# A change to a kernel

A Trainium2 kernel in raw Bass. Each change is traced through the code before it is run; then its result is given, and at the end why.

## The inputs

From the reference program:

~~~python
kernel_name = 'mk_seq_preln_d1_jaxref_r8_72a439'
_drawn_inputs = setup_inputs
def setup_inputs(seed: int=0):
    np.random.seed(seed)
    _w = jnp.asarray
    def _L0_attn_setup():
        import jax, jax.numpy as jnp
        import numpy as np
        B, N, D = (4, 512, 128)
        H, F = (16, 128)
        HD = D // H
        key = jax.random.key(seed)
        k1, k2, k3, k4, k5 = jax.random.split(key, 5)
        x = jax.random.normal(k1, (B, N, D), dtype=jnp.float32)
        W_qkv = jax.random.normal(k2, (3 * D, D), dtype=jnp.float32) * np.sqrt(2.0 / D)
        proj = jax.random.normal(k3, (H, HD, F), dtype=jnp.float32) / np.sqrt(HD)
        W_out = jax.random.normal(k4, (D, D), dtype=jnp.float32) * np.sqrt(2.0 / D)
        b_out = jnp.zeros((D,), dtype=jnp.float32)
        return {'x': x, 'W_qkv': W_qkv, 'proj': proj, 'W_out': W_out, 'b_out': b_out}
    _L0_attn_in = _L0_attn_setup()
    def _L0_ffn_setup():
        import jax, jax.numpy as jnp
        import numpy as np
        EMBED_DIM = 128
        HIDDEN_DIM = 512
        NUM_EXPERTS = 8
        TOP_K = 2
        key = jax.random.key(seed)
        ks = jax.random.split(key, 4)
        std1 = float(np.sqrt(2.0 / EMBED_DIM))
        std2 = float(np.sqrt(2.0 / HIDDEN_DIM))
        x = jax.random.normal(ks[0], (1, 256, EMBED_DIM), dtype=jnp.float32)
        w_router = jax.random.normal(ks[1], (EMBED_DIM, NUM_EXPERTS), dtype=jnp.float32) * 0.02
        w1 = jax.random.normal(ks[2], (NUM_EXPERTS, EMBED_DIM, HIDDEN_DIM), dtype=jnp.float32) * std1
        b1 = jnp.zeros((NUM_EXPERTS, HIDDEN_DIM), dtype=jnp.float32)
        w2 = jax.random.normal(ks[3], (NUM_EXPERTS, HIDDEN_DIM, EMBED_DIM), dtype=jnp.float32) * std2
        b2 = jnp.zeros((NUM_EXPERTS, EMBED_DIM), dtype=jnp.float32)
        return {'x': x, 'w_router': w_router, 'w1': w1, 'b1': b1, 'w2': w2, 'b2': b2}
    _L0_ffn_in = _L0_ffn_setup()
    _d = {'L0_attn_x': _L0_attn_in['x'], 'L0_attn_W_qkv': _L0_attn_in['W_qkv'], 'L0_attn_proj': _L0_attn_in['proj'], 'L0_attn_W_out': _L0_attn_in['W_out'], 'L0_attn_b_out': _L0_attn_in['b_out'], 'L0_ffn_w_router': _L0_ffn_in['w_router'], 'L0_ffn_w1': _L0_ffn_in['w1'], 'L0_ffn_b1': _L0_ffn_in['b1'], 'L0_ffn_w2': _L0_ffn_in['w2'], 'L0_ffn_b2': _L0_ffn_in['b2']}
    _x0 = _d['L0_attn_x']
    _d['L0_attn_x'] = jax.random.normal(jax.random.fold_in(jax.random.key(seed), 1), (8, 256, 128), dtype=_x0.dtype)
    del _x0
    return _d
def setup_inputs(seed=0):
    import zlib
    import numpy as np
    out = dict(_drawn_inputs(seed))
    spreads = {'L0_attn_b_out': (0.0, 0.1), 'L0_ffn_b1': (0.0, 0.377), 'L0_ffn_b2': (0.0, 0.378)}
    factors = {}
    for name, (base, spread) in spreads.items():
        noise = np.random.default_rng([zlib.crc32(name.encode()), seed]).standard_normal(out[name].shape)
        drawn = base * np.exp(spread * noise) if base else spread * noise
        out[name] = jnp.asarray(drawn.astype(out[name].dtype))
    for name, factor in factors.items():
        out[name] = (out[name] * factor).astype(out[name].dtype)
    return out
~~~

## The kernel

This version passes the check below. Parts that the changes do not touch are left out, as marked.

~~~python
import math
from contextlib import ExitStack
import concourse.bass as bass
from concourse import mybir
F32 = mybir.dt.float32
F32R = mybir.dt.float32r
BF16 = mybir.dt.bfloat16
U32 = mybir.dt.uint32
I32 = mybir.dt.int32
ALU = mybir.AluOpType
ACT = mybir.ActivationFunctionType
AX = mybir.AxisListType
P = 128
D = 128
B, N = 8, 256
T = B * N // P
TPB = N // P
H, HD, F = 16, 8, 128
G = 4
HG = H // G
KS = 97
U = 16
RING = 4
FR = 8
SLOT = 16
CH = 4
TC = T // CH
E, HID = 8, 512
C = HID // P
EPS = 1e-5
WARM_UP = 3
CONSTS = 5
RT = 4
NR = T // RT
ROW = 130
BT = 256
CAP = T * P + BT
NB = 23
EARLY = 5
NSMALL = 4
NBIG = NB - NSMALL - EARLY
ER = 3
TRASH = E * CAP
XG_ROWS = TRASH + BT
FAR = 1 << 20
XS = 6
WS = 4
YS = 4
GS = 3
MS = 4
GT = 512
TG = GT // P
NG = T // TG
CV = dict(expert=(0, E), base=(E, 2 * E), thr=(2 * E, 3 * E), one=(3 * E, 4 * E), full=(4 * E, 5 * E),
          following=(5 * E, 6 * E), half=(6 * E, 7 * E), blk=(7 * E, 7 * E + NB), blkrow=(7 * E + NB, 7 * E + 2 * NB))
CV_COLS = 7 * E + 2 * NB
def build(nc, x, wqkvT, proj3, woT, bout, wr, wcat, b1, b2, ident, upper, cvec, dest, xg, y2, out):
    with ExitStack() as ctx:
        def sb(name, shape, dt=F32):
            return ctx.enter_context(nc.sbuf_tensor(name, shape, dt))
        def ps(name, shape):
            return ctx.enter_context(nc.psum_tensor(name, shape, F32))
        def sem(name):
            return ctx.enter_context(nc.semaphore(name))
# ... lines 65 to 80 left out
        fill = sb("fill", [P, 2, ROW])
        half_neg = sb("half_neg", [P, TC])
        warm = sb("warm", [P, 1])
        x_all = sb("x_all", [P, T, D])
        stats = sb("stats", [P, T, 6])
        mv = sb("mv", [P, T, 2])
# ... lines 87 to 91 left out
        stack = sb("stack", [P, 2, G, 2, N], F32R)
        exps = sb("exps", [P, RING, 512])
        feats = sb("feats", [P, FR, 512])
        kvT = sb("kvT", [P, 2 * F])
        kv_z = sb("kv_z", [F, H, 2 * SLOT])
        atT = sb("atT", [P, 2 * N])
        rden = sb("rden", [P, TPB * H])
        attn = sb("attn", [P, TPB, D])
        attnT = sb("attnT", [D, N])
        stats2 = sb("stats2", [P, TPB, 6])
        mv2 = sb("mv2", [P, TPB, 2])
        rstd2 = sb("rstd2", [P, TPB])
        xn2 = sb("xn2", [P, 2, 2, RT, ROW])
        xn2T = sb("xn2T", [D, 2, N])
        lmax = sb("lmax", [P, T])
        ls = sb("ls", [P, T, E])
        lexp = sb("lexp", [P, T, E])
        lsum = sb("lsum", [P, T])
        top8 = sb("top8", [P, T, 8])
        etop = sb("etop", [P, T, 2])
        topi = sb("topi", [P, T, 8], U32)
        topf = sb("topf", [P, T, 2])
        chosen = sb("chosen", [P, T, 2, E])
        mask = sb("mask", [P, T, E], BF16)
        run = sb("run", [P, NR, E], BF16)
        part = sb("part", [P, E])
        rank_s = sb("rank_s", [P, RT, E])
        prod = sb("prod", [P, RT, 2, E])
        posf = sb("posf", [P, T, 2])
        posu = sb("posu", [P, T, 2], U32)
        nblk = sb("nblk", [P, E])
        nfloor = sb("nfloor", [P, E])
        odd = sb("odd", [P, E])
        odd_upto = sb("odd_upto", [P, E])
        small = sb("small", [P, E])
        small_upto = sb("small_upto", [P, E])
        big = sb("big", [P, E + 1])
        small_row = sb("small_row", [P, E + 1])
        taken_upto = sb("taken_upto", [P, E + 1])
        taken = sb("taken", [P, E + 1])
        from_row = sb("from_row", [P, E])
        first_row = sb("first_row", [P, 1])
# ... lines 134 to 141 left out
        endi = sb("endi", [P, E], I32)
# ... lines 143 to 149 left out
        def of_spare(n):
            given[0] += n
            assert given[0] <= 4 * HID
            return spare[:, given[0] - n:given[0]]
# ... lines 154 to 158 left out
        over = of_spare(E * E).rearrange("p (e j) -> p e j", e=E)
# ... lines 160 to 181 left out
        def gel_of(ring, k, a):
            return ring[k % GS][:, a, :].rearrange("p (c n) -> p c n", c=2)[:, :, 0:halves(k) * P]
        def cvec_of(name):
            return cv[:, CV[name][0]:CV[name][1]]
# ... lines 186 to 194 left out
        count_ps = [x_ps[:, 2 * T * E + E * i:2 * T * E + E * (i + 1)] for i in range(2)]
# ... lines 196 to 239 left out
        x1_done = sem("x1_done")
        l2_stats = sem("l2_stats")
        l2_mv = sem("l2_mv")
        l2_veps = sem("l2_veps")
        l2_rstd = sem("l2_rstd")
# ... lines 245 to 249 left out
        wlo_done = sem("wlo_done")
# ... lines 251 to 265 left out
        count_mm = sem("count_mm")
        counted = sem("counted")
        bias_set = sem("bias_set")
        list_done = sem("list_done")
        ends_done = sem("ends_done")
        fill_set = sem("fill_set")
        filled = sem("filled")
# ... lines 273 to 293 left out
        def xnT_bank(c):
            return x_ps if c % 2 == 0 else kv_ps
        def halves(k):
            return 1 if k >= NB - NSMALL else 2
        def outs(k):
            return sum(halves(i) for i in range(k))
        def sent_upto(s, k):
            return 16 * sum(halves(i) for i in range(s, k, YS))
        def tiles_of(r):
            return r * RT, (r + 1) * RT
        block = ctx.enter_context(nc.Block())
        @block.sync
        def _(sp):
# ... lines 307 to 317 left out
            def stack_batch(b):
                k = b % 2
                for g in range(G):
                    there = stack_first[g] if b == 0 else stack_in[k]
                    rows = slice(32 * g, 32 * g + 32)
                    for at, src in ((0, hi_v), (32, lo_v), (64, hi_v)):
                        sp.dma_start(st_f[at:at + 32, k, g, :, :], src[rows, :, b, :]).then_inc(there, 16)
            sp.dma_start(woT_s[:], woT).then_inc(consts_in, 16)
            sp.dma_start(bout_s[:], bout).then_inc(consts_in, 16)
# ... lines 327 to 331 left out
            sp.dma_start(dest_s[:], dest).then_inc(route_in, 16)
            sp.wait_ge(fill_set, 1)
            sp.dma_start(xg[TRASH:TRASH + BT, :].rearrange("(p j) w -> p j w", j=2), fill[:]).then_inc(filled, 16)
            sp.wait_ge(hi_done, 1)
            sp.wait_ge(lo_done, 1)
            stack_batch(0)
            stack_batch(1)
            for b in range(2, B):
# ... lines 340 to 342 left out
                stack_batch(b)
                sp.wait_ge(wlo_done, 2 * (b - 1))
                sp.dma_start(w_raw[:, b % 2, :, :], wcat[b]).then_inc(w_in[b % 2], 16)
            sp.wait_ge(feat_mm, B * U)
            sp.wait_ge(list_done, 2)
            sp.wait_ge(wlo_done, 2 * E)
            sp.wait_ge(vz_done, 2 * B)
            def w1_of(k):
                s = k % WS
                if k >= WS:
                    sp.wait_ge(hid_mm, C * (k - WS + 1))
                    sp.wait_ge(gelu_done, C * (k - WS + 1))
                e = sp.value_load(ei[0:1, k:k + 1], min_val=0, max_val=E - 1)
                sp.dma_start(w1_slot_f[s], w1_f[:, bass.ds(e, 1), :, :]).then_inc(w1_in[s], 16)
            def rows_of(k):
                s = k % XS
                if k >= XS:
                    sp.wait_ge(xT_mm, k - XS + 1)
                    sp.wait_ge(tag_done, k - XS + 1)
                row = sp.value_load(rowi[0:1, k:k + 1], min_val=0, max_val=TRASH)
                sp.dma_start(xgs[:, s, 0:halves(k), :],
                             xg[bass.ds(row, halves(k) * P), :].rearrange("(j p) w -> p j w", p=P)
                             ).then_inc(xg_in[s], 16)
            for k in range(WS):
                w1_of(k)
            for r in range(ER):
                sp.wait_ge(sent[r], 32 * RT)
            for k in range(EARLY):
                rows_of(k)
            sp.wait_ge(ends_done, 1)
            for e in range(E):
                row = sp.value_load(endi[0:1, e:e + 1], min_val=0, max_val=TRASH)
                sp.dma_start(xg[bass.ds(row, BT), :].rearrange("(p j) w -> p j w", j=2), fill[:]).then_inc(filled, 16)
            w1_of(WS)
            sp.wait_ge(list_done, 4)
            for r in range(ER, NR):
                sp.wait_ge(sent[r], 32 * RT)
            sp.wait_ge(filled, 16 * (E + 1))
            rows_of(EARLY)
            for k in range(WS + 1, NB):
# ... lines 383 to 397 left out
        def _(pool):
            pool.memset(half_neg[:], -0.5).then_inc(pool_set, 1)
            pool.memset(fill[:], 0.0).then_inc(pool_set, 1)
            pool.wait_ge(pool_set, 2)
            pool.memset(proj_st[96:97, :].bitcast(F32), 1.0).then_inc(ones_set, 1)
            pool.wait_ge(ones_set, 1)
            pool.memset(fill[:].bitcast(U32)[:, :, D], FAR).then_inc(fill_set, 1)
            pool.wait_ge(fill_set, 1)
            for c in range(CH):
                ts = slice(c * TC, (c + 1) * TC)
                pool.wait_ge(ln_mv, TC * (c + 1))
                pool.tensor_scalar(rstd[:, ts], mv[:, ts, 1], EPS, None, ALU.add).then_inc(ln_veps, 1)
                pool.wait_ge(ln_veps, c + 1)
                pool.tensor_tensor(rstd[:, ts], rstd[:, ts], half_neg[:], ALU.pow).then_inc(ln_rstd, 1)
            pool.wait_ge(ln_rstd, CH)
            for k in range(2):
# ... lines 414 to 422 left out
            def v_z_of(b):
                pool.wait_ge(v_done, b // 2 + 1)
                if b >= 2:
                    pool.wait_ge(feat_used, b * U - (2 * U - 8))
                dst = v_z[:, b % 2, :, :, :].rearrange("p j (s l h) c -> p l (j s) h c", s=2, l=2)
                for l in range(2):
                    pool.tensor_copy(dst[:, l, :, :, SLOT * l:SLOT * l + HD], v_src[:, b, l]).then_inc(vz_done, 1)
            def rstd2_of(b):
                pool.wait_ge(l2_mv, 2 * b + 2)
                pool.tensor_scalar(rstd2[:], mv2[:, :, 1], EPS, None, ALU.add).then_inc(l2_veps, 1)
                pool.wait_ge(l2_veps, b + 1)
                pool.tensor_tensor(rstd2[:], rstd2[:], half_neg[:, 0:TPB], ALU.pow).then_inc(l2_rstd, 1)
            def dest_of(b):
                k, at = b // 2 % 2, TPB * (b % 2)
                if b >= 4:
                    pool.wait_ge(sent[b // 2 - 2], 32 * RT)
                for c in range(2):
                    pool.tensor_copy(xn2_u[:, k, c, at:at + TPB, D], dest_s[:, c, b * TPB:(b + 1) * TPB]).then_inc(dest_set, 1)
            def norm_of(b):
                rstd2_of(b)
                pool.wait_ge(l2_rstd, b + 1)
                k, at = b // 2 % 2, TPB * (b % 2)
                if b >= 4:
                    pool.wait_ge(xn2T_ps, b - 3)
                    pool.wait_ge(xn2_twice, b - 3)
                    pool.wait_ge(sent[b // 2 - 2], 32 * RT)
                for j in range(TPB):
                    t = b * TPB + j
                    pool.tensor_scalar(xn2[:, k, 0, at + j, 0:D], x_all[:, t, :], mv2[:, j, 0:1], rstd2[:, j:j + 1],
                                       ALU.subtract, ALU.mult).then_inc(l2_xn, 1)
                dest_of(b)
            def w_lo_of(e):
                pool.wait_ge(whi_done, 2 * e + 2)
                pool.tensor_tensor(w1[:, e, 1, :], w_raw[:, e % 2, 0, :], w1_f[:, e, 0, :],
                                   ALU.subtract).then_inc(wlo_done, 1)
                pool.tensor_tensor(w2[:, e, :, 1, :], w_raw[:, e % 2, 1, :].rearrange("p (c d) -> p c d", d=D),
                                   w2[:, e, :, 0, :].bitcast(F32), ALU.subtract).then_inc(wlo_done, 1)
            def send(r, c, lo=0, hi=RT):
                t0, t1 = tiles_of(r)
                pool.wait_ge(gates_done, r + 1)
                pool.wait_ge(pos_done, r + 1)
                pool.wait_ge(dest_set, 4 * (r + 1))
                if c:
                    pool.wait_ge(xn2_twice, 2 * (r + 1))
                else:
                    pool.wait_ge(l2_xn, t1)
                for t in range(t0 + lo, t0 + hi):
                    pool.indirect_dma_start(out=xg, out_offset=bass.IndirectOffsetOnAxis(posu[:, t, c:c + 1], 0),
                                            in_=xn2[:, r % 2, c, t - t0, :], in_offset=None, bounds_check=XG_ROWS - 1,
                                            oob_is_err=False).then_inc(sent[r], 16)
            v_z_of(0)
            for b in range(B):
# ... lines 475 to 486 left out
                if b == 5:
                    send(0, 0)
                    send(0, 1)
                if b == 6:
                    w_lo_of(5)
                    w_lo_of(6)
                    send(1, 0)
                if b == 7:
                    w_lo_of(7)
                    send(1, 1)
            rstd2_of(B - 2)
            dest_of(B - 2)
            send(NR - 2, 0)
            send(NR - 2, 1, 0, RT - 1)
            rstd2_of(B - 1)
            dest_of(B - 1)
            send(NR - 2, 1, RT - 1, RT)
            send(NR - 1, 0)
            send(NR - 1, 1)
            for k in range(NB):
                s = k % YS
                pool.wait_ge(tag_done, k + 1)
                for j in range(halves(k)):
                    pool.wait_ge(yout_done, outs(k) + j + 1)
                    pool.indirect_dma_start(out=y2, out_offset=bass.IndirectOffsetOnAxis(tag_u[:, k % MS, j, 0:1], 0),
                                            in_=y_out[s][:, j, :], in_offset=None, bounds_check=2 * T * P - 1,
                                            oob_is_err=False).then_inc(y_sent[s], 16)
        @block.vector
        def _(dve):
            def stats_of(c):
                for t in range(c * TC, (c + 1) * TC):
                    dve.bn_stats(stats[:, t, :], x_all[:, t, :]).then_inc(ln_stats, 1)
                dve.wait_ge(ln_stats, (c + 1) * TC)
                for t in range(c * TC, (c + 1) * TC):
                    dve.bn_aggr(mv[:, t, :], stats[:, t, :]).then_inc(ln_mv, 1)
            def norm_of(c):
                dve.wait_ge(ln_rstd, c + 1)
                if c >= 2:
                    dve.wait_ge(xnT_ps, c - 1)
                for j in range(TC):
                    t = c * TC + j
                    dve.tensor_scalar(xn[:, c % 2, j, :], x_all[:, t, :], mv[:, t, 0:1], rstd[:, t:t + 1],
                                      ALU.subtract, ALU.mult).then_inc(ln_xn, 1)
            def lo_of(c):
                dve.wait_ge(hi_done, c + 1)
                cs = slice(c * TC * P, (c + 1) * TC * P)
                dve.tensor_tensor(qk_lo[:, :, cs], feat_ps[:, 2 * (c % 2):2 * (c % 2) + 2, :],
                                  qk_hi[:, :, cs].bitcast(F32), ALU.subtract).then_inc(lo_done, 1)
# ... lines 535 to 554 left out
                              ALU.subtract).then_inc(proj_split, 1)
            lo_of(2)
            lo_of(3)
            dve.wait_ge(route_in, 3 * 16)
            dve.tensor_copy(upper_b[:], upper_s[:]).then_inc(ones_done, 1)
            by_head = mix_ps[:].rearrange("p (t c) -> p t c", c=SLOT)
            def l2_stats_of(b):
                dve.wait_ge(x1_done, b + 1)
                for j in range(TPB):
                    dve.bn_stats(stats2[:, j, :], x_all[:, b * TPB + j, :]).then_inc(l2_stats, 1)
            def l2_mv_of(b):
                dve.wait_ge(l2_stats, b * 2 + 2)
                for j in range(TPB):
                    dve.bn_aggr(mv2[:, j, :], stats2[:, j, :]).then_inc(l2_mv, 1)
            def den_of(b):
                dve.wait_ge(atok_ps, b + 1)
                dve.tensor_scalar(rden[:], by_head[:, :, HD], 1e-8, None, ALU.add).then_inc(den_done, 1)
            def rden_of(b):
                dve.wait_ge(den_done, b + 1)
                dve.reciprocal(rden[:], rden[:]).then_inc(rden_done, 1)
            def attn_of(b):
                dve.wait_ge(rden_done, b + 1)
                dve.tensor_tensor(attn[:].rearrange("p j (h d) -> p (j h) d", d=HD), by_head[:, :, 0:HD],
                                  rden[:].rearrange("p (t o) -> p t o", o=1).to_broadcast((P, TPB * H, HD)),
                                  ALU.mult).then_inc(attn_done, 1)
            def x1_of(b):
                dve.wait_ge(y_mm, b + 1)
                dve.tensor_tensor(x_b[:, b, :], mix_ps[:, 0:TPB * D], x_b[:, b, :], ALU.add).then_inc(x1_done, 1)
            steps = 0
            def link(ins):
                nonlocal steps
                steps += 1
                ins.then_inc(route, 1)
            def linked():
                dve.wait_ge(route, steps)
            def over_experts(a, n):
                return a.rearrange("p (t o) -> p t o", o=1).to_broadcast((P, n, E))
            def lmax_of(r):
                t0, t1 = tiles_of(r)
                dve.wait_ge(logit_mm, (r + 1) * RT // TPB)
                link(dve.tensor_reduce(lmax[:, t0:t1], logit_ps[:, t0:t1, :], AX.X, ALU.max))
            def shift_of(r):
                t0, t1 = tiles_of(r)
                linked()
                dve.tensor_tensor(ls[:, t0:t1, :], logit_ps[:, t0:t1, :], over_experts(lmax[:, t0:t1], RT),
                                  ALU.subtract).then_inc(shifted, 1)
            def top_of(r):
                t0, t1 = tiles_of(r)
                dve.wait_ge(shifted, r + 1)
                for t in range(t0, t1):
                    ins = dve.max(top8[:, t, :], ls[:, t, :])
                ins.then_inc(topped, 1)
            def top_index_of(r):
                t0, t1 = tiles_of(r)
                dve.wait_ge(topped, r + 1)
                for t in range(t0, t1):
                    ins = dve.max_index(topi[:, t, :], top8[:, t, :], ls[:, t, :])
                link(ins)
            def topf_of(r):
                t0, t1 = tiles_of(r)
                linked()
                link(dve.tensor_copy(topf[:, t0:t1, :], topi[:, t0:t1, 0:2]))
            def chosen_of(r):
                t0, t1 = tiles_of(r)
                linked()
                en = cvec_of("expert").rearrange("p (o e) -> p o e", o=1).to_broadcast((P, 2 * RT, E))
                tf = topf[:, t0:t1, :].rearrange("p t (c o) -> p (t c) o", o=1).to_broadcast((P, 2 * RT, E))
                link(dve.tensor_tensor(chosen[:, t0:t1].rearrange("p t c e -> p (t c) e"), en, tf, ALU.is_equal))
            def mask_of(r):
                t0, t1 = tiles_of(r)
                linked()
                dve.tensor_tensor(mask[:, t0:t1, :], chosen[:, t0:t1, 0, :], chosen[:, t0:t1, 1, :],
                                  ALU.add).then_inc(mask_done, 1)
            def run_of(r):
                t0, t1 = tiles_of(r)
                dve.wait_ge(mask_done, r + 1)
                by_e = mask[:, t0:t1, :].rearrange("p t e -> p e t")
                link(dve.tensor_reduce(part[:], by_e, AX.X, ALU.add))
                linked()
                if r == 0:
                    dve.tensor_copy(run[:, 0, :], part[:]).then_inc(run_done, 1)
                else:
                    dve.wait_ge(run_done, r)
                    dve.tensor_tensor(run[:, r, :], run[:, r - 1, :], part[:], ALU.add).then_inc(run_done, 1)
            def rank_of(r):
                t0, t1 = tiles_of(r)
                dve.wait_ge(rank_mm, r + 1)
                base = cvec_of("base").rearrange("p (o e) -> p o e", o=1).to_broadcast((P, RT, E))
                dve.tensor_tensor(rank_s[:], rank_ps[:, t0:t1, :], base, ALU.add).then_inc(rank_done, 1)
            def prod_of(r):
                t0, t1 = tiles_of(r)
                dve.wait_ge(rank_done, r + 1)
                rank = rank_s[:].rearrange("p t (o e) -> p t o e", o=1).to_broadcast((P, RT, 2, E))
                link(dve.tensor_tensor(prod[:], chosen[:, t0:t1], rank, ALU.mult))
            def pos_of(r):
                t0, t1 = tiles_of(r)
                linked()
                link(dve.tensor_reduce(posf[:, t0:t1, :], prod[:], AX.X, ALU.add))
            def posu_of(r):
                t0, t1 = tiles_of(r)
                linked()
                dve.tensor_copy(posu[:, t0:t1, :], posf[:, t0:t1, :]).then_inc(pos_done, 1)
            def lsum_of(r):
                t0, t1 = tiles_of(r)
                dve.wait_ge(lexp_done, 2 * r + 2)
                link(dve.tensor_reduce(lsum[:, t0:t1], lexp[:, t0:t1, :], AX.X, ALU.add))
            def rsum_of(r):
                t0, t1 = tiles_of(r)
                linked()
                link(dve.reciprocal(lsum[:, t0:t1], lsum[:, t0:t1]))
            def gates_of(r):
                t0, t1 = tiles_of(r)
                linked()
                if r >= 2:
                    dve.wait_ge(sent[r - 2], 32 * RT)
                rs = lsum[:, t0:t1].rearrange("p (t o) -> p t o", o=1).to_broadcast((P, RT, 2))
                dve.tensor_tensor(xn2[:, r % 2, :, :, D + 1].rearrange("p c t -> p t c"), etop[:, t0:t1, :], rs, ALU.mult).then_inc(gates_done, 1)
            def norm2_of(b):
                dve.wait_ge(l2_rstd, b + 1)
                k, at = b // 2 % 2, TPB * (b % 2)
                dve.wait_ge(xn2T_ps, b - 3)
                dve.wait_ge(xn2_twice, b - 3)
                dve.wait_ge(sent[b // 2 - 2], 32 * RT)
                for j in range(TPB):
                    t = b * TPB + j
                    dve.tensor_scalar(xn2[:, k, 0, at + j, 0:D], x_all[:, t, :], mv2[:, j, 0:1], rstd2[:, j:j + 1],
                                      ALU.subtract, ALU.mult).then_inc(l2_xn, 1)
            def stops(upto_e, n):
                return upto_e.rearrange("p (o e) -> p o e", o=1).to_broadcast((P, n, E))
            def numbers(n):
                return cvec_of("blk")[:, 0:n].rearrange("p (k o) -> p k o", o=1).to_broadcast((P, n, E))
            def compared(out, cnt, name, op):
                over_e = cnt.rearrange("p (e o) -> p e o", o=1).to_broadcast((P, E, E))
                steps_e = cvec_of(name).rearrange("p (o j) -> p o j", o=1).to_broadcast((P, E, E))
                return dve.tensor_tensor(out, over_e, steps_e, op)
            def early_blocks():
                n = EARLY
                dve.wait_ge(count_mm, 1)
                compared(over, count_ps[0], "full", ALU.is_ge).then_inc(counted, 1)
                dve.wait_ge(counted, 1)
                link(dve.tensor_reduce(nblk[:], over, AX.X, ALU.add))
                linked()
                link(dve.tensor_tensor_scan(upto[:], cvec_of("one"), nblk[:], 0.0, ALU.mult, ALU.add))
                linked()
                link(dve.tensor_tensor(past[:, 0:n, :], stops(upto[:], n), numbers(n), ALU.is_le))
                link(dve.scalar_tensor_tensor(out=from_row[:], in0=upto[:], scalar=-float(BT),
                                              in1=cvec_of("following"), op0=ALU.mult, op1=ALU.add))
                linked()
                link(dve.tensor_reduce(eblk[:, 0:n], past[:, 0:n, :], AX.X, ALU.add))
                link(dve.tensor_tensor(pastn[:, 0:n, :], past[:, 0:n, :], stops(from_row[:], n), ALU.mult))
                linked()
                dve.tensor_scalar(ei[:, 0:n], eblk[:, 0:n], float(E - 1), None, ALU.min).then_inc(list_done, 1)
                link(dve.tensor_reduce(first[:, 0:n], pastn[:, 0:n, :], AX.X, ALU.max))
                linked()
                link(dve.scalar_tensor_tensor(out=rowf[:, 0:n], in0=first[:, 0:n], scalar=0.0,
                                              in1=cvec_of("blkrow")[:, 0:n], op0=ALU.max, op1=ALU.add))
                linked()
                dve.tensor_scalar(rowi[:, 0:n], rowf[:, 0:n], float(TRASH), None, ALU.min).then_inc(list_done, 1)
                link(dve.tensor_scalar(taken_upto[:, 1:E + 1], upto[:], float(EARLY), None, ALU.min))
                linked()
                dve.wait_ge(taken_set, 1)
                dve.tensor_tensor(taken[:, 0:E], taken_upto[:, 1:E + 1], taken_upto[:, 0:E],
                                  ALU.subtract).then_inc(taken_set, 1)
            def last_blocks():
                n, m, at = NB - EARLY, NBIG, EARLY
                cnt = count_ps[1]
                dve.wait_ge(count_mm, 2)
                compared(over, cnt, "thr", ALU.is_gt).then_inc(counted, 1)
                compared(over_half, cnt, "half", ALU.is_gt).then_inc(counted, 1)
                dve.tensor_tensor(endi[:], cnt, cvec_of("base"), ALU.add).then_inc(ends_done, 1)
                dve.wait_ge(counted, 3)
                dve.wait_ge(taken_set, 2)
                link(dve.tensor_reduce(nblk[:], over, AX.X, ALU.add))
# ... lines 728 to 756 left out
                link(dve.tensor_tensor(pastn[:, 0:m, :], past[:, 0:m, :], stops(from_row[:], m), ALU.mult))
                dve.tensor_scalar(ei[:, at:NB], eblk[:, 0:n], float(E - 1), None, ALU.min).then_inc(list_done, 1)
                linked()
                link(dve.tensor_reduce(first[:, 0:n], pastn[:, 0:n, :], AX.X, ALU.max))
# ... lines 761 to 764 left out
                linked()
                dve.tensor_scalar(rowi[:, at:NB], rowf[:, 0:n], float(TRASH), None, ALU.min).then_inc(list_done, 1)
            def biases_of(full):
                n = EARLY if full else NB - EARLY
                at = 0 if full else EARLY
                dve.wait_ge(list_done, 2 if full else 4)
                mine = eblk[:, 0:n].rearrange("p (k o) -> p k o", o=1).to_broadcast((P, n, E))
                each = cvec_of("expert").rearrange("p (o e) -> p o e", o=1).to_broadcast((P, n, E))
                link(dve.tensor_tensor(is_e[:, 0:n, :], each, mine, ALU.is_equal))
                linked()
                for c in range(C):
                    b1_c = b1_s[:, :, c].rearrange("p (o e) -> p o e", o=1).to_broadcast((P, n, E))
                    link(dve.tensor_tensor(b1_e[:, 0:n, c, :], is_e[:, 0:n, :], b1_c, ALU.mult))
                linked()
                dve.tensor_reduce(b1_blk[:, at:at + n, :], b1_e[:, 0:n, :, :], AX.X, ALU.add).then_inc(bias_set, 1)
            before = {13: lmax_of, 14: shift_of, 15: top_of}
            behind = {0: top_index_of, 1: topf_of, 2: chosen_of, 3: mask_of, 4: run_of, 5: lsum_of, 6: rsum_of,
                      9: rank_of, 10: prod_of, 11: pos_of, 12: posu_of, 13: gates_of}
            for b in range(B):
                for u in range(U):
# ... lines 785 to 804 left out
                    if b >= 1 and u == 15:
                        if b == 1:
                            dve.wait_ge(xb_done, 1)
                        x1_of(b - 1)
            r = NR - 2
            top_index_of(r)
            l2_stats_of(B - 2)
            topf_of(r)
            l2_mv_of(B - 2)
            chosen_of(r)
            mask_of(r)
            run_of(r)
            lsum_of(r)
            rsum_of(r)
            gates_of(r)
            dve.wait_ge(count_mm, 1)
            rank_of(r)
            prod_of(r)
            pos_of(r)
            posu_of(r)
            norm2_of(B - 2)
            den_of(B - 1)
            rden_of(B - 1)
            attn_of(B - 1)
            dve.wait_ge(wlo_done, 2 * E)
            early_blocks()
            x1_of(B - 1)
            l2_stats_of(B - 1)
            l2_mv_of(B - 1)
            biases_of(True)
            norm2_of(B - 1)
            r = NR - 1
            lmax_of(r)
            shift_of(r)
            top_of(r)
            top_index_of(r)
            topf_of(r)
            chosen_of(r)
            mask_of(r)
            run_of(r)
            dve.wait_ge(count_mm, 2)
            rank_of(r)
            prod_of(r)
# ... lines 848 to 853 left out
            def x_lo_of(k):
                dve.wait_ge(xhi_done, k + 1)
                if k >= WS:
                    dve.wait_ge(hid_mm, C * (k - WS + 1))
                w = halves(k) * P
                dve.tensor_tensor(x_lo[k % WS][:, 0:w], xT_ps[k % 2][:, 0:w], x_hi[k % WS][:, 0:w].bitcast(F32),
                                  ALU.subtract).then_inc(xlo_done, 1)
            def gel_hi_of(k):
                dve.wait_ge(gelu_done, C * k + 2)
                if k >= GS:
                    dve.wait_ge(down_mm, k - GS + 1)
                dve.tensor_copy(gel_of(gel_hi, k, 0), gel_of(gel, k, 0)).then_inc(ghi_dve, 1)
            def gel_lo_of(k, a):
                if a:
                    dve.wait_ge(ghi_act, k + 1)
                else:
                    dve.wait_ge(ghi_dve, k + 1)
                dve.tensor_tensor(gel_of(gel_lo, k, a), gel_of(gel, k, a), gel_of(gel_hi, k, a).bitcast(F32),
                                  ALU.subtract).then_inc(glo_done, 1)
            def tag_of(k):
                dve.wait_ge(xg_in[k % XS], 16 * (k // XS + 1))
                if k >= MS:
                    dve.wait_ge(y_sent[(k - MS) % YS], sent_upto((k - MS) % YS, k - MS + 1))
                dve.tensor_copy(tag[:, k % MS, 0:halves(k), :], xgs[:, k % XS, 0:halves(k), D:ROW]).then_inc(tag_done, 1)
            def y_of(k):
                s = k % YS
                dve.wait_ge(ysum_done, outs(k + 1))
                if k >= YS:
                    dve.wait_ge(y_sent[s], sent_upto(s, k))
                for j in range(halves(k)):
                    dve.scalar_tensor_tensor(out=y_out[s][:, j, :], in0=y_ps[k % 2][:, j, D:2 * D],
                                             scalar=tag[:, k % MS, j, 1:2], in1=y_sum[s][:, j, :],
                                             op0=ALU.mult, op1=ALU.add).then_inc(yout_done, 1)
# ... lines 887 to 915 left out
        def _(act):
            def xnT_of(c):
                act.wait_ge(xnT_ps, c + 1)
                if c >= 2:
                    act.wait_ge(v_mm, c - 1)
                act.copy(xnT[:, c % 2, :], xnT_bank(c)[:]).then_inc(xnT_sb, 1)
            def hi_of(c):
                act.wait_ge(qk_mm, c + 1)
                act.copy(qk_hi[:, :, c * TC * P:(c + 1) * TC * P],
                         feat_ps[:, 2 * (c % 2):2 * (c % 2) + 2, :]).then_inc(hi_done, 1)
            def v_of(c):
                act.wait_ge(v_mm, c + 1)
                act.copy(v_all[:, c * TC:(c + 1) * TC, :],
                         mix_ps[:].rearrange("p (t d) -> p t d", d=D)).then_inc(v_done, 1)
# ... lines 930 to 941 left out
            def atT_of(b):
                act.wait_ge(feat_used, b * U + U)
                act.copy(atT[:], at_ps[:]).then_inc(atT_sb, 1)
            def attnT_of(b):
                act.wait_ge(attnT_ps, b + 1)
                act.copy(attnT[:], at_ps[:, 0:N]).then_inc(attnT_sb, 1)
            def xn2T_of(b):
                act.wait_ge(xn2T_ps, b + 1)
                if b >= 2:
                    act.wait_ge(logit_mm, b - 1)
                act.copy(xn2T[:, b % 2, :], at_ps[:, N:2 * N]).then_inc(xn2T_sb, 1)
            def xn2_twice_of(b):
                k, at = b // 2 % 2, TPB * (b % 2)
                act.wait_ge(l2_xn, 2 * b + 2)
                if b >= 4:
                    act.wait_ge(sent[b // 2 - 2], 32 * RT)
                act.copy(xn2[:, k, 1, at:at + TPB, 0:D], xn2[:, k, 0, at:at + TPB, 0:D]).then_inc(xn2_twice, 1)
            def lexp_of(r):
                t0, t1 = tiles_of(r)
                act.wait_ge(shifted, r + 1)
                act.activation(lexp[:, t0:t1, :], ls[:, t0:t1, :], ACT.Exp).then_inc(lexp_done, 1)
                act.wait_ge(topped, r + 1)
                act.activation(etop[:, t0:t1, :], top8[:, t0:t1, 0:2], ACT.Exp).then_inc(lexp_done, 1)
            act.wait_ge(pool_set, 6)
            for b in range(B):
                k = b % 2
                for u in range(U):
# ... lines 969 to 989 left out
                    if b >= 1 and u == 12:
                        attnT_of(b - 1)
                    if u == 13:
                        act.wait_ge(kvz_ps, b + 1)
                        src = kv_ps[:, 2 * F:4 * F].rearrange("p (s h l c) -> p l s h c", s=2, h=HG, l=2)
                        dst = kv_z[:].rearrange("p (s l h) c -> p l s h c", s=2, l=2)
                        for l in range(2):
                            cp = act.copy(dst[:, l, :, :, SLOT * l:SLOT * l + SLOT], src[:, l])
                        cp.then_inc(kvz_sb, 1)
                    if b in (4, 6) and u == 3:
                        lexp_of((b - 4) // 2)
            lexp_of(NR - 2)
            atT_of(B - 1)
            xn2T_of(B - 2)
            xn2_twice_of(B - 2)
            attnT_of(B - 1)
            xn2T_of(B - 1)
            xn2_twice_of(B - 1)
            lexp_of(NR - 1)
            act.activation(warm[:], half_neg[:, 0:1], ACT.Gelu_apprx_tanh)
            def x_hi_of(k):
                act.wait_ge(xT_mm, k + 1)
                if k >= WS:
                    act.wait_ge(hid_mm, C * (k - WS + 1))
                w = halves(k) * P
                act.copy(x_hi[k % WS][:, 0:w], xT_ps[k % 2][:, 0:w]).then_inc(xhi_done, 1)
            def y_hi_of(k):
                s = k % YS
                act.wait_ge(down_mm, k + 1)
                act.wait_ge(tag_done, k + 1)
                if k >= YS:
                    act.wait_ge(yout_done, outs(k - YS + 1))
                for j in range(halves(k)):
                    act.activation(y_sum[s][:, j, :], y_ps[k % 2][:, j, 0:D], ACT.Copy,
                                   scale=tag[:, k % MS, j, 1:2]).then_inc(ysum_done, 1)
# ... lines 1025 to 1050 left out
        def _(pe):
# ... lines 1052 to 1055 left out
            def xnT_of(c):
                pe.wait_ge(ln_xn, TC * (c + 1))
                if c >= 2:
                    pe.wait_ge(xnT_sb, c - 1)
                for j in range(TC):
                    mm = pe.transpose(xnT_bank(c)[:, j * P:(j + 1) * P], xn[:, c % 2, j, :], ident_s[:])
                mm.then_inc(xnT_ps, 1)
            def qk_of(c):
                pe.wait_ge(xnT_sb, c + 1)
                if c >= 2:
                    pe.wait_ge(lo_done, c - 1)
                for s in range(2):
                    mm = pe.matmul(feat_ps[:, 2 * (c % 2) + s, :], wqkvT_s[:, s * D:(s + 1) * D], xnT[:, c % 2, :],
                                   start=True, stop=True)
                mm.then_inc(qk_mm, 1)
            def v_of(c):
                if c:
                    pe.wait_ge(v_done, c)
                for j in range(TC):
                    mm = pe.matmul(mix_ps[:, j * D:(j + 1) * D], xnT[:, c % 2, j * P:(j + 1) * P],
                                   wqkvT_s[:, 2 * D:3 * D], start=True, stop=True)
                mm.then_inc(v_mm, 1)
            def keep_busy(n):
                for _ in range(n):
                    pe.matmul(at_ps[:, 0:3 * D], wqkvT_s[:, 0:P], wqkvT_s[:], start=True, stop=True)
# ... lines 1081 to 1093 left out
            def feature(k, u):
                bank = u % RING
                if u < 8:
                    g, j = u // 2, u % 2
                    mm = pe.matmul(feat_ps[:, bank, :], stack[0:KS, k, g, 1, j * P:(j + 1) * P],
                                   proj_st[:, g * 512:(g + 1) * 512], start=True, stop=True)
                else:
                    for h in (2 * (u - 8), 2 * (u - 8) + 1):
                        mm = pe.matmul(feat_ps[:, bank, (h % 2) * N:(h % 2 + 1) * N],
                                       proj_st[:, h * F:(h + 1) * F], stack[0:KS, k, h // HG, 0, :],
                                       start=True, stop=True)
                mm.then_inc(feat_mm, 1)
            def kv_round(k, u):
                g, j = u // 2, u % 2
                for h in range(HG):
                    mm = pe.matmul(kv_ps[32 * h:32 * h + 32, (g // 2) * F:(g // 2 + 1) * F],
                                   v_z[:, k, j, HG * g + h, :], feats[:, u, h * F:(h + 1) * F],
                                   start=(g % 2 == 0 and j == 0), stop=(g % 2 == 1 and j == 1))
                mm.then_inc(feat_used, 1)
            def attn_round(g):
                for h in range(HG):
                    mm = pe.matmul(at_ps[32 * h:32 * h + 32, (g // 2) * N:(g // 2 + 1) * N],
                                   kv_z[:, HG * g + h, :], feats[:, 2 * g + h // 2, (h % 2) * N:(h % 2 + 1) * N],
                                   start=(g % 2 == 0), stop=(g % 2 == 1))
                mm.then_inc(feat_used, 2)
            def atok_of(b):
                pe.wait_ge(atT_sb, b + 1)
                for j in range(TPB):
                    for s in range(2):
                        mm = pe.transpose(mix_ps[:, (2 * j + s) * P:(2 * j + s + 1) * P],
                                          atT[:, s * N + j * P:s * N + (j + 1) * P], ident_s[:])
                mm.then_inc(atok_ps, 1)
            def attnT_of(b):
                pe.wait_ge(attn_done, b + 1)
                for j in range(TPB):
                    mm = pe.transpose(at_ps[:, j * P:(j + 1) * P], attn[:, j, :], ident_s[:])
                mm.then_inc(attnT_ps, 1)
            def y_of(b):
                pe.wait_ge(attnT_sb, b + 1)
                for j in range(TPB):
                    mm = pe.matmul(mix_ps[:, j * D:(j + 1) * D], attnT[:, j * P:(j + 1) * P], woT_s[:],
                                   start=True, stop=True)
                mm.then_inc(y_mm, 1)
            def xn2T_of(b):
                pe.wait_ge(l2_xn, b * 2 + 2)
                pe.wait_ge(atT_sb, b + 2 if b < B - 1 else B)
                for j in range(TPB):
                    mm = pe.transpose(at_ps[:, N + j * P:N + (j + 1) * P], xn2[:, b // 2 % 2, 0, TPB * (b % 2) + j, 0:D],
                                      ident_s[:])
                mm.then_inc(xn2T_ps, 1)
            def logits_of(b):
                pe.wait_ge(xn2T_sb, b + 1)
                for j in range(TPB):
                    mm = pe.matmul(logit_ps[:, b * TPB + j, :], xn2T[:, b % 2, j * P:(j + 1) * P], wr_s[:],
                                   start=True, stop=True)
                mm.then_inc(logit_mm, 1)
            def ranks_of(r):
                t0, t1 = tiles_of(r)
                pe.wait_ge(mask_done, r + 1)
                pe.matmul(rank_ps[:, t0:t1, :], upper_b[:], mask[:, t0:t1, :], start=True, stop=False)
                if r:
                    pe.wait_ge(run_done, r)
                    earlier = run[:, r - 1, :].rearrange("p (o e) -> p o e", o=1).to_broadcast((P, RT, E))
                    pe.matmul(rank_ps[:, t0:t1, :], ones_b[:], earlier, start=False, stop=False)
                for s in range(1, RT):
                    mm = pe.matmul(rank_ps[:, t0 + s:t1, :], ones_b[:], mask[:, t0:t1 - s, :], start=False,
                                   stop=(s == RT - 1))
                mm.then_inc(rank_mm, 1)
            for b in range(B):
# ... lines 1163 to 1165 left out
                for u in range(U):
# ... lines 1167 to 1187 left out
                    if b >= 1 and u == 7:
                        if b >= 2:
                            pe.wait_ge(x1_done, b - 1)
                        atok_of(b - 1)
                    if b >= 2 and u == (8 if b % 2 else 10):
# ... lines 1193 to 1208 left out
                    if b >= 1 and u == 14:
                        if b == 1:
                            pe.wait_ge(consts_in, 16 * CONSTS)
                        y_of(b - 1)
                    if u == 15:
                        pe.wait_ge(kvz_sb, b + 1)
                        attn_round(0)
            pe.wait_ge(feat_done, B * U)
            for g in (1, 2, 3):
                attn_round(g)
            def counts_of(r, i):
                pe.wait_ge(run_done, r + 1)
                pe.matmul(count_ps[i], ones_b[:], run[:, r, :], start=True, stop=True).then_inc(count_mm, 1)
            ranks_of(NR - 2)
            counts_of(NR - 2, 0)
            pe.wait_ge(x1_done, B - 1)
            atok_of(B - 1)
            xn2T_of(B - 2)
            pe.wait_ge(rank_done, NR - 1)
            pe.wait_ge(counted, 1)
            logits_of(B - 2)
            pe.wait_ge(xn2T_sb, B - 1)
            attnT_of(B - 1)
            y_of(B - 1)
            xn2T_of(B - 1)
            logits_of(B - 1)
            ranks_of(NR - 1)
            counts_of(NR - 1, 1)
            pe.wait_ge(rank_done, NR)
            pe.wait_ge(counted, 3)
            pe.wait_ge(ends_done, 1)
            pe.wait_ge(x1_done, B)
            def x_of(k):
                s = k % XS
                pe.wait_ge(xg_in[s], 16 * (k // XS + 1))
                if k >= 2:
                    pe.wait_ge(xlo_done, k - 1)
                for j in range(halves(k)):
                    mm = pe.transpose(xT_ps[k % 2][:, j * P:(j + 1) * P], xgs[:, s, j, 0:D], ident_s[:])
                mm.then_inc(xT_mm, 1)
# ... lines 1249 to 1302 left out
_OUT = (B, N, D)
def kernel(L0_attn_x, L0_attn_W_qkv, L0_attn_proj, L0_attn_W_out, L0_attn_b_out, L0_ffn_w_router,
# ... lines 1305 to 1315 left out
    for name, row in (("expert", np.arange(E)), ("base", CAP * np.arange(E)), ("thr", BT * np.arange(E)),
                      ("one", np.ones(E)), ("half", BT * np.arange(E) + P), ("full", BT * (np.arange(E) + 1)), ("following", CAP * (np.arange(E) + 1)), ("blk", np.arange(NB)), ("blkrow", BT * np.arange(NB))):
# ... lines 1318 to 1321 left out
    arrays = {
# ... lines 1323 to 1326 left out
        "bout": np.tile(np.asarray(L0_attn_b_out).reshape(1, D), (P, 1)),
# ... lines 1328 to 1338 left out
    args = [nc.dram_tensor(k, v.shape, mybir.dt.from_np(v.dtype), kind="ExternalInput").ap() for k, v in arrays.items()]
    out = nc.dram_tensor("out", (T * P, D), F32, kind="ExternalOutput").ap()
    y2 = nc.dram_tensor("y2", (2 * T * P, D), F32, kind="Internal").ap()
    xg = nc.dram_tensor("xg", (XG_ROWS, ROW), F32, kind="Internal").ap()
# ... lines 1343 to 1346 left out
~~~

## The check

Each version is built for the chip and then run in the instruction-level simulator with its race detector on. The run must end, and the outputs must be finite and agree with the reference within bounds. A version can fail by a data race, a semaphore race, a deadlock, NaN or inf, wrong values, a read of memory that it has not written, or a refusal by the build. The simulator fills memory that was never written with NaN and refuses most reads of bytes that still belong to an earlier tile.

## Change 1, to the kernel above

~~~diff
--- before.py
+++ after.py
@@ -121,6 +121,7 @@
         posu = sb("posu", [P, T, 2], U32)
         nblk = sb("nblk", [P, E])
         nfloor = sb("nfloor", [P, E])
+        early_n = sb("early_n", [P, E])
         odd = sb("odd", [P, E])
         odd_upto = sb("odd_upto", [P, E])
         small = sb("small", [P, E])
@@ -370,7 +371,7 @@
             for k in range(EARLY):
                 rows_of(k)
             sp.wait_ge(ends_done, 1)
-            for e in range(E):
+            for e in range(E // 2, E):
                 row = sp.value_load(endi[0:1, e:e + 1], min_val=0, max_val=TRASH)
                 sp.dma_start(xg[bass.ds(row, BT), :].rearrange("(p j) w -> p j w", j=2), fill[:]).then_inc(filled, 16)
             w1_of(WS)
@@ -496,11 +497,11 @@
                     send(1, 1)
             rstd2_of(B - 2)
             dest_of(B - 2)
-            send(NR - 2, 0)
-            send(NR - 2, 1, 0, RT - 1)
+            send(NR - 2, 0, 0, 2)
             rstd2_of(B - 1)
             dest_of(B - 1)
-            send(NR - 2, 1, RT - 1, RT)
+            send(NR - 2, 0, 2, RT)
+            send(NR - 2, 1)
             send(NR - 1, 0)
             send(NR - 1, 1)
             for k in range(NB):
@@ -689,9 +690,9 @@
                 return dve.tensor_tensor(out, over_e, steps_e, op)
             def early_blocks():
                 n = EARLY
-                dve.wait_ge(count_mm, 1)
-                compared(over, count_ps[0], "full", ALU.is_ge).then_inc(counted, 1)
                 dve.wait_ge(counted, 1)
+                link(compared(over, early_n[:], "full", ALU.is_ge))
+                linked()
                 link(dve.tensor_reduce(nblk[:], over, AX.X, ALU.add))
                 linked()
                 link(dve.tensor_tensor_scan(upto[:], cvec_of("one"), nblk[:], 0.0, ALU.mult, ALU.add))
@@ -814,25 +815,26 @@
             chosen_of(r)
             mask_of(r)
             run_of(r)
+            den_of(B - 1)
             lsum_of(r)
+            rden_of(B - 1)
             rsum_of(r)
+            attn_of(B - 1)
             gates_of(r)
             dve.wait_ge(count_mm, 1)
+            dve.tensor_copy(early_n[:], count_ps[0]).then_inc(counted, 1)
             rank_of(r)
             prod_of(r)
             pos_of(r)
             posu_of(r)
-            norm2_of(B - 2)
-            den_of(B - 1)
-            rden_of(B - 1)
-            attn_of(B - 1)
-            dve.wait_ge(wlo_done, 2 * E)
-            early_blocks()
             x1_of(B - 1)
             l2_stats_of(B - 1)
             l2_mv_of(B - 1)
+            norm2_of(B - 2)
+            norm2_of(B - 1)
+            dve.wait_ge(wlo_done, 2 * E)
+            early_blocks()
             biases_of(True)
-            norm2_of(B - 1)
             r = NR - 1
             lmax_of(r)
             shift_of(r)
@@ -1000,13 +1002,18 @@
                         lexp_of((b - 4) // 2)
             lexp_of(NR - 2)
             atT_of(B - 1)
+            attnT_of(B - 1)
             xn2T_of(B - 2)
             xn2_twice_of(B - 2)
-            attnT_of(B - 1)
             xn2T_of(B - 1)
             xn2_twice_of(B - 1)
             lexp_of(NR - 1)
             act.activation(warm[:], half_neg[:, 0:1], ACT.Gelu_apprx_tanh)
+            act.wait_ge(fill_set, 1)
+            act.wait_ge(ends_done, 1)
+            for e in range(E // 2):
+                row = act.value_load(endi[0:1, e:e + 1], min_val=0, max_val=TRASH)
+                act.dma_start(xg[bass.ds(row, BT), :].rearrange("(p j) w -> p j w", j=2), fill[:]).then_inc(filled, 16)
             def x_hi_of(k):
                 act.wait_ge(xT_mm, k + 1)
                 if k >= WS:
@@ -1219,17 +1226,17 @@
             def counts_of(r, i):
                 pe.wait_ge(run_done, r + 1)
                 pe.matmul(count_ps[i], ones_b[:], run[:, r, :], start=True, stop=True).then_inc(count_mm, 1)
+            pe.wait_ge(x1_done, B - 1)
+            atok_of(B - 1)
             ranks_of(NR - 2)
             counts_of(NR - 2, 0)
-            pe.wait_ge(x1_done, B - 1)
-            atok_of(B - 1)
+            attnT_of(B - 1)
+            y_of(B - 1)
             xn2T_of(B - 2)
             pe.wait_ge(rank_done, NR - 1)
             pe.wait_ge(counted, 1)
             logits_of(B - 2)
             pe.wait_ge(xn2T_sb, B - 1)
-            attnT_of(B - 1)
-            y_of(B - 1)
             xn2T_of(B - 1)
             logits_of(B - 1)
             ranks_of(NR - 1)
~~~

### Trace

1. Hunks in order.
 - Adds `early_n` [P, E] in SBUF, 32 bytes per partition.
 - sp: the fill loop covers experts 4..7; it touches `endi`, `fill`, `xg`, `filled`.
 - pool: `send(NR-2, 0)` is cut into tiles 0..1 and 2..3 around `rstd2_of(B-1)` and `dest_of(B-1)`; `send(NR-2, 1)` is whole and later.
 - dve `early_blocks`: compares `early_n` instead of `count_ps[0]`, linked on `route`.
 - dve tail: `den_of`, `rden_of`, `attn_of` of batch 7 move up; a copy from `count_ps[0]` to `early_n` increments `counted`; `x1_of`, `l2_stats_of`, `l2_mv_of` of batch 7 now precede `norm2_of(B-2)`; `norm2_of(B-1)` precedes `early_blocks`.
 - act: `attnT_of(B-1)` moves before `xn2T_of(B-2)`; fills of experts 0..3 are added.
 - pe: `atok_of(B-1)` precedes `ranks_of(NR-2)`; `attnT_of` and `y_of` of batch 7 precede `xn2T_of(B-2)`.

2. `early_n`: who writes it before the read? `dve.tensor_copy(early_n[:], count_ps[0]).then_inc(counted, 1)` runs after `wait_ge(count_mm, 1)`, and `early_blocks` begins with `dve.wait_ge(counted, 1)`. VectorE may read PSUM and write SBUF. `counted` goes 1 here, then 3 from two comparisons in `last_blocks`, matching `dve.wait_ge(counted, 3)`. The compare is now linked and followed by `linked()`, so `over` is complete before the reduce. Closed.

3. The x_ps bank: can pe write it while dve reads `count_ps[0]` or `rank_ps`? After `counts_of(NR-2, 0)`, pe touches at_ps and mix_ps, then waits `rank_done` 3 and `counted` 1 before `logits_of(B-2)`. The copy and `rank_of(2)` both finish before those values. The copy itself waits for `count_mm` 1, which comes after the rank matmuls in pe order. Closed.

4. Fills: 4 on act, 4 on sp, 1 earlier to the trash rows, each 16. The total is 144, and sp waits `16 * (E + 1)` = 144, reachable only by all nine. Act waits `fill_set` 1 and `ends_done` 1 before loading `endi`. Rows at each expert's end lie CAP = 2304 apart and BT = 256 long, so the fills are disjoint from one another and from rows that were sent. Closed.

5. Early attention of batch 7: is there a cycle? Pe waits `x1_done` 7, produced at b = 7, u = 15 on dve, then `atT_sb` 8 from act. Act first runs `lexp_of(2)`, which needs `shifted` and `topped` 3. The dictionary `before` gives these steps a place inside the loop, but the lines that call it are left out; that prefix is unchanged. Dve's `den_of(7)` waits `atok_ps` 8, and for `ranks_of(2)` and `counts_of(2, 0)` pe needs nothing later than `mask_of(2)` and `run_of(2)`, both issued before `den_of`. `attn_of(7)` gives `attn_done` 8, pe transposes, act gives `attnT_sb` 8 (now its next step), pe gives `y_mm` 8, dve reaches `x1_of(7)`. No cycle appears.

6. Banks in that stretch. `attnT_of(7)` writes at_ps columns 0..255 after `atT_sb` 8, which `atok_of(7)` awaited. `xn2T_of(6)` writes at_ps columns 256..511, the same bank; `y_of(7)` before it waited `attnT_sb` 8, so act's read is over. `y_of(7)` writes mix_ps after `attn_done` 8 has ended the reads through `by_head`. Closed.

7. The `route` counts: `den_of`, `rden_of`, `attn_of` use `den_done`, `rden_done`, `attn_done` and never `link`. The waits in `rsum_of` and `gates_of` therefore keep their exact step counts. Closed.

8. The statistics of layer norm two. The buffers are `mv2 = sb("mv2", [P, TPB, 2])` and `rstd2 = sb("rstd2", [P, TPB])`: TPB = 2 columns, one copy, indexed by j alone. Does anything read batch 6's values after batch 7 overwrites them?
 Previously dve issued `l2_mv_of(6)`, `norm2_of(6)`, then `l2_mv_of(7)`, `norm2_of(7)`. Now it issues `l2_mv_of(6)`, ..., `x1_of(7)`, `l2_stats_of(7)`, `l2_mv_of(7)`, `norm2_of(6)`, `norm2_of(7)`.

9. Values on `mv2`: `l2_mv_of(7)` runs `dve.bn_aggr(mv2[:, j, :], ...)` for j = 0, 1, taking `l2_mv` from 14 to 16. Then `norm2_of(6)` uses `mv2[:, j, 0:1]` with tiles 12 and 13 of `x_all`. Those bytes are batch 7's means, or still in flight, as there is no wait on `l2_mv` in `norm2_of`. Batch 6 is thus normalized with the wrong mean.

10. Order on `rstd2`: pool's `rstd2_of(7)` does `pool.wait_ge(l2_mv, 16)` and then writes `rstd2` twice. `norm2_of(6)` waits `l2_rstd` 7, met by `rstd2_of(6)`, and reads `rstd2[:, j:j + 1]`. Is there a wait between that read and pool's write? Pool stands between the two batches at `dest_of(6)`, which waits `sent[1]` 128, and `send(2, 0, 0, 2)`, which waits `gates_done` 3, `pos_done` 3, `dest_set` 12 and `l2_xn` t1 = 12. Tiles up to 12 are batches 0..5, so `l2_xn` 12 does not include batch 6's 13th and 14th increments. `rstd2_of(7)` itself waits only `l2_mv` 16 before its first write, and that is now incremented before `norm2_of(6)` issues. Previously `l2_mv` 16 stood behind `norm2_of(6)` on the in-order vector queue, with waits on x1 between. Nothing orders the write against the read now: ScalarE, VectorE and GpSimd have independent streams ordered by semaphores alone, as the Trainium skill's architecture overview states.

11. Order on `mv2` across engines: `rstd2_of(6)` on pool reads `mv2[:, :, 1]` after `l2_mv` 14. Dve's `l2_mv_of(7)` formerly followed `norm2_of(6)`, whose `wait_ge(l2_rstd, 7)` proved that read done. Its only waits now are `l2_stats` 16 and, upstream, `x1_done` 8 and `y_mm` 8; neither chain includes pool's `l2_rstd` 7. Pool may still be busy with sends for earlier rounds when dve overwrites `mv2`. This is a second unordered pair.

12. Remaining sends: tiles 2..3 and the c = 1 half of round 2 still total 8 increments of 16 = 128 = `32 * RT`. `send(2, 1)` waits `xn2_twice` 6, batches 0..5, already reachable. `dest_of(7)` waits only `sent[1]`. No deadlock comes from the split.

13. Forecast: the run has no cycle and no illegal operand in the printed lines; parts of `last_blocks` and the expert loops are left out and unchanged. The fault is moving `l2_mv_of(7)` ahead of `norm2_of(6)` over single-copy `mv2` and `rstd2`. Two pairs between pool and dve lose their ordering on every schedule, and the detector meets these before any output is compared. The wrong mean for batch 6 would give finite wrong values, ranked behind. A data race is expected.

Verdict before the run: it fails with a data race (chance of passing: 3 in 100).

### Result

The version failed with a data race.

~~~text
RaceCondition: Single-core race (core 0)
WRITE(mv2) without proper synchronization with prior op READ(mv2) which is Pool instruction #109, but this WRITE is only synchronized with Pool instructions through #100.
Prior Instruction I-1263 :  PL TensorScalarPtr wait:S[l2_mv]>=14 out=[dt.float32@rstd2_set:[[2, 128], [1, 2]]] in=[dt.float32@mv2_set+1:[[4, 128], [2, 2]], 0.00001] op0=AluOpType.add reverse0=False op1=AluOpType.bypass reverse1=False apply_transpose=False is_tensor_scalar_addr=False is_scalar_tensor_tensor=False is_tensor_tensor_scan=False negate_second_output=False  update:S[l2_veps]++1
Current Instruction I-2221 : DVE BNStatsAggregate wait:S[l2_stats]>=16 out=[dt.float32@mv2_set:[[4, 128], [1, 2]]] in=[dt.float32@stats2_set:[[12, 128], [1, 6]]]  update:S[l2_mv]++1
~~~

## Trying a fix

Step 11's pair: I-1263 is the Pool read of `mv2` in `rstd2_of(B - 2)`, I-2221 the write in `l2_mv_of(B - 1)`. The aggregation must follow `norm2_of(B - 2)`, which waits `l2_rstd` 7; that order also cures steps 9 and 10, without second buffers.

~~~diff
--- before.py
+++ after.py
@@ -830,6 +830,6 @@
             x1_of(B - 1)
             l2_stats_of(B - 1)
+            norm2_of(B - 2)
             l2_mv_of(B - 1)
-            norm2_of(B - 2)
             norm2_of(B - 1)
             dve.wait_ge(wlo_done, 2 * E)
~~~

`norm2_of(B - 2)` waits for Pool's use of `mv2` and reads both single copies before the in-order vector queue reaches `l2_mv_of(B - 1)`. Its increments to `l2_mv` 16 then release `rstd2_of(B - 1)`. No count changes, and batch 6's scale needs only `l2_mv` 14, so no cycle forms. The remaining risk is a fault hidden by this one, in left-out lines or around the fills on ScalarE's queue; the printed waits make a pass likely. Chance of passing: 88 in 100.

The patched version failed with a data race.

~~~text
RaceCondition: Single-core race (core 0)
WRITE(mv2) without proper synchronization with prior op READ(mv2) which is DVE instruction #317, but this WRITE is only synchronized with DVE instructions through #316.
Prior Instruction I-2224 : DVE TensorScalarPtr wait:S[sent_1]>=128 out=[dt.float32@xn2_set+1040:[[2080, 128], [1, 128]]] in=[dt.float32@x_all_set+1536:[[2048, 128], [1, 128]], dt.float32@mv2_set:[[4, 128], [1, 1]], dt.float32@rstd2_set:[[2, 128], [1, 1]]] op0=AluOpType.subtract reverse0=False op1=AluOpType.mult reverse1=False apply_transpose=False is_tensor_scalar_addr=False is_scalar_tensor_tensor=False is_tensor_tensor_scan=False negate_second_output=False  update:S[l2_xn]++1
Current Instruction I-2227 : DVE BNStatsAggregate wait:S[l2_stats]>=16 out=[dt.float32@mv2_set:[[4, 128], [1, 2]]] in=[dt.float32@stats2_set:[[12, 128], [1, 6]]]  update:S[l2_mv]++1
~~~

### A second try, on top of the first

The first pair is gone; the patch fell short on the vector queue. I-2224 is the j = 0 multiply of `norm2_of(B - 2)` (tile 12, `x_all` offset 12 * 128 = 1536), reading `mv2` as DVE instruction #317. I-2227, the first `bn_aggr` of `l2_mv_of(B - 1)`, writes it, synchronized only through #316: its `l2_stats` 16 comes from `l2_stats_of(B - 1)`, issued before the read. Between two VectorE instructions the checker does not take queue order alone as completion. In the original, `x1_of(B - 1)` stood between: its `y_mm` 8 came from `y_of(B - 1)`, issued after `xn2T_of(B - 2)` had waited `l2_xn` 14. Change 1 moved both, losing that proof. This repair waits for the two normalizations themselves. `l2_xn` counts TPB = 2 per batch, so seven batches give 14; that wait also covers `rstd2` through `l2_mv` 16.

~~~diff
--- before.py
+++ after.py
@@ -831,4 +831,5 @@
             l2_stats_of(B - 1)
             norm2_of(B - 2)
+            dve.wait_ge(l2_xn, TPB * (B - 1))
             l2_mv_of(B - 1)
             norm2_of(B - 1)
~~~

`l2_xn` reaches 14 only when both tiles of batch 6 are normalized, so `mv2` is free when `bn_aggr` writes it, and Pool's write of `rstd2` inherits that order through `l2_mv` 16. Increments 15 and 16 come later on the waiting queue, so the wait is not ambiguous, and nothing it counts depends on batch 7's statistics. A fault past this point, among the new fills or the block lists, has not been run yet and remains the main risk. Chance of passing: 88 in 100.

The patched version passed the check.

The run confirms the wait for `l2_xn` 14; the patched version was not run on a chip. This cures the fault: batch 6's statistics are used up before batch 7 replaces them. Try 1's "that order also cures steps 9 and 10" claimed too much: queue order alone did not satisfy the checker. The patch gives up running `l2_mv_of(B - 1)` ahead of `norm2_of(B - 2)`. The fills and reordered sends passed only together with the rest. That the first twelve increments of `l2_xn` are those of batches 0 to 5 rests on calls of `norm_of` in left-out lines.

## Why change 1 failed

The deciding rule is from the Trainium skill's architecture overview: engines run in parallel and only semaphores order them. Before the change `norm2_of(B - 2)` stood ahead of `l2_mv_of(B - 1)`, and its wait for `l2_rstd` protected Pool's read.

Within VectorE the checker also wants a wait or an explicit drain between a read and a later instruction's write that replaces its bytes. The chain through `y_mm` supplied it before.

A chip would be harmed (not run). Pool could read batch 7's variances, and `norm2_of(6)`, issued behind batch 7's `bn_aggr`, could take the wrong mean.

The trace in hindsight. Step 11 decided it: it names the reported pair.

- Step 4, "Rows at each expert's end lie CAP = 2304 apart": `endi` is count plus base, so the spacing is 2304 plus the difference of counts. The fills stay disjoint, since a count is at most 2048 and 2048 + 256 = 2304.
- Step 11, "Its only waits now are": upstream on VectorE also stands `dve.wait_ge(sent[r - 2], 32 * RT)` in `gates_of(2)`, `sent[0]` at 128, a wait for sends that Pool issued before `rstd2_of(6)`. It does not cover Pool's read there.
- Step 12, "tiles 2..3 and the c = 1 half of round 2 still total 8 increments": those are 2 + 4 = 6; tiles 0..1 supply the other 2.

The bank reasoning of steps 3 and 6 rests on left-out allocations. The message settles step 11; step 9's wrong mean and step 10's `rstd2` race were not reported, and the patched version has neither.

To carry over. When a change moves one batch's statistics ahead of the previous batch's use of them, count the copies of each statistics buffer. Then check which wait, still ahead of the new write, proves that every read of the old values is over, on the other engine and on the writing engine itself.
